# A change to a kernel

A Trainium2 kernel in raw Bass. Each change is traced through the code before it is run; then its result is given, and at the end why.

## The inputs

From the reference program:

~~~python
kernel_name = 'mk_gnn_resnorm_d1_gnn_r8_1a9384'
_drawn_inputs = setup_inputs
def setup_inputs(seed: int=0):
    np.random.seed(seed)
    _w = jnp.asarray
    def _rec_inputs():
        import jax
        import jax.numpy as jnp
        _gk = jax.random.key(seed)
        x = -0.0006008 + 1.001 * jax.random.normal(jax.random.fold_in(_gk, 1), (6250, 128), jnp.float32)
        _s = jax.random.randint(jax.random.fold_in(_gk, 2), (50000,), 0, 6250, jnp.int32)
        _d = jax.random.randint(jax.random.fold_in(_gk, 3), (50000,), 0, 6250, jnp.int32)
        _loop = jnp.arange(6250, dtype=jnp.int32)
        src = jnp.concatenate([_s, _d, _loop])
        dst = jnp.concatenate([_d, _s, _loop])
        _o = jnp.argsort(dst, stable=True)
        src = src[_o]
        dst = dst[_o]
        edge_attr_128 = 0.000167468 + 1.0002 * jax.random.normal(jax.random.fold_in(_gk, 11), (106250, 128), jnp.float32)
        return (x, src, dst, edge_attr_128)
    x, src, dst, edge_attr_128 = _rec_inputs()
    def _L0_gnn_setup():
        import jax, jax.numpy as jnp
        import numpy as np
        N_NODES = 2500
        N_EDGES = 40000
        D = 128
        LN_EPS = 1e-05
        key = jax.random.key(seed)
        k1, k2, k3, k4 = jax.random.split(key, 4)
        x = jax.random.normal(k1, (N_NODES, D), dtype=jnp.float32)
        edge_index = jax.random.randint(k2, (2, N_EDGES), 0, N_NODES, dtype=jnp.int64)
        edge_attr = jax.random.normal(k3, (N_EDGES, D), dtype=jnp.float32)
        W = jax.random.normal(k4, (3 * D, D), dtype=jnp.float32) / np.sqrt(3 * D)
        b = jnp.zeros((D,), dtype=jnp.float32)
        gamma = jnp.ones((D,), dtype=jnp.float32)
        beta = jnp.zeros((D,), dtype=jnp.float32)
        return {'x': x, 'edge_index': edge_index, 'edge_attr': edge_attr, 'W': W, 'b': b, 'gamma': gamma, 'beta': beta}
    _L0_gnn_all = _L0_gnn_setup()
    _L0_gnn_in = {k: v for k, v in _L0_gnn_all.items() if k in ('W', 'b', 'gamma', 'beta')}
    del _L0_gnn_all
    return {'x': x, 'src': src, 'dst': dst, 'edge_attr_128': edge_attr_128, 'L0_gnn_W': _L0_gnn_in['W'], 'L0_gnn_b': _L0_gnn_in['b'], 'L0_gnn_gamma': _L0_gnn_in['gamma'], 'L0_gnn_beta': _L0_gnn_in['beta']}
def setup_inputs(seed=0):
    import zlib
    import numpy as np
    out = dict(_drawn_inputs(seed))
    spreads = {'L0_gnn_b': (0.0, 0.1), 'L0_gnn_gamma': (1.0, 0.2), 'L0_gnn_beta': (0.0, 0.1)}
    factors = {}
    for name, (base, spread) in spreads.items():
        noise = np.random.default_rng([zlib.crc32(name.encode()), seed]).standard_normal(out[name].shape)
        drawn = base * np.exp(spread * noise) if base else spread * noise
        out[name] = jnp.asarray(drawn.astype(out[name].dtype))
    for name, factor in factors.items():
        out[name] = (out[name] * factor).astype(out[name].dtype)
    return out
~~~

## The kernel

This version passes the check below. Parts that the changes do not touch are left out, as marked.

~~~python
from contextlib import ExitStack
import concourse.bass as bass
from concourse import mybir
ALU = mybir.AluOpType
ACT = mybir.ActivationFunctionType
AX = mybir.AxisListType
F32 = mybir.dt.float32
BF16 = mybir.dt.bfloat16
I32 = mybir.dt.int32
P = 128
D = 128
TILES = 4
GROUP = TILES * P
RUN = GROUP // 2
ZW = D + 4
EPS = 1e-5
C_ID, C_ROW, C_TRI, C_IOTA, C_RUN, C_END = 0, P, 2 * P, 3 * P, 3 * P + 1, 3 * P + 5
def constants():
    import numpy as np
    c = np.zeros((P, C_END), np.float32)
    p = np.arange(P)
    c[:, C_ID:C_ID + P] = np.eye(P)
    c[:, C_ROW:C_ROW + P] = p[None, :] + 1
    c[:, C_TRI:C_TRI + P] = p[:, None] < p[None, :]
    c[:, C_IOTA] = p
    c[:, C_RUN:C_RUN + 4] = p[:, None] + P * np.arange(4)[None, :]
    return c
def gnn_kernel(nc, x, src, dst, edge, W, b, gamma, beta, consts, out):
    N, E = x.shape[0], edge.shape[0]
    BLOCKS = -(-N // P)
    LASTN = N - (BLOCKS - 1) * P
    PAIRS = -(-E // (2 * GROUP))
    NPAD = P * BLOCKS
    WIN_MAX = NPAD - P
    LASTE = E - (PAIRS - 1) * 2 * GROUP
    TAIL = LASTE - GROUP
    RUNS = (PAIRS * 2 * GROUP + BLOCKS * (RUN - 1)) // RUN
    RUNS += -RUNS % 16
    QUADS = PAIRS // 2
    OCTS = RUNS // 16
    CLEAR = RUNS
    ZROWS = (RUNS + 1 + BLOCKS) * RUN
    CH = 7
    CHUNKS = BLOCKS // CH
    assert 0 < TAIL <= GROUP and 2 < PAIRS <= P and BLOCKS == CH * CHUNKS and CHUNKS == 7 and RUNS <= 4 * P
    assert PAIRS % 2 == 0
    TN = 2 * TILES * PAIRS
    xb_rows = nc.dram_tensor("xb_rows", [NPAD, D], F32, kind="Internal").ap()
    sorted_rows = nc.dram_tensor("sorted_rows", [ZROWS, ZW], F32, kind="Internal").ap()
    with ExitStack() as ctx:
        def sb(name, shape, dt=F32):
            return ctx.enter_context(nc.sbuf_tensor(name, shape, dt))
        def ps(name, shape, dt=F32):
            return ctx.enter_context(nc.psum_tensor(name, shape, dt))
        def sem(name):
            return ctx.enter_context(nc.semaphore(name))
        con = sb("con", [P, C_END])
# ... lines 58 to 61 left out
        total = sb("total", [P, BLOCKS, D])
        xa = sb("xa", [P, BLOCKS, D])
        sched = sb("sched", [1, 2, 4 * P], I32)
        wmean = sb("wmean", [P, 4])
        bias2 = sb("bias2", [P, 2, D])
        ones = sb("ones", [P, P])
        ones_h = sb("ones_h", [P, P], BF16)
        tri_h = sb("tri_h", [P, P], BF16)
        ident_h = sb("ident_h", [P, P], BF16)
        early = xa[:].rearrange("p b d -> p (b d)")
        ids_i = early[:, 0:4 * GROUP].bitcast(I32).rearrange("p (n e) -> p n e", n=2)
        ids_f = early[:, 4 * GROUP:8 * GROUP].rearrange("p (n e) -> p n e", n=2)
        diag = early[:, 8 * GROUP:8 * GROUP + 6 * P].rearrange("p (n s k) -> p n s k", n=3, s=2)
        low_c = early[:, 8 * GROUP + 6 * P:8 * GROUP + 6 * P + TN].bitcast(I32).rearrange("p (q s k) -> p q s k", s=2, k=TILES)
        low_h = sb("low_h", [P, 2 * GROUP], BF16)
        high_h = sb("high_h", [P, 2 * GROUP], BF16)
        src_i = sb("src_i", [P, PAIRS, 2, TILES], I32)
        dst_i = sb("dst_i", [P, PAIRS, 2, TILES], I32)
        place = sb("place", [P, PAIRS, 2, TILES])
        block_h = sb("block_h", [P, TN], BF16)
        member = sb("member", [P, BLOCKS, TN], BF16)
        span = sb("span", [P, 4, 2])
        win_f = sb("win_f", [P, PAIRS, 2])
        win_i = sb("win_i", [P, 2 * PAIRS], I32)
        flags = sb("flags", [P, 2, 2 * PAIRS + 4], I32)
        count_f = sb("count_f", [P, BLOCKS])
        count_i = sb("count_i", [P, 2, BLOCKS], I32)
        runs = sb("runs", [P, BLOCKS])
        ends = sb("ends", [P, BLOCKS])
        past_end = sb("past_end", [P, 4, BLOCKS])
        run_cols = sb("run_cols", [P, 3, 4])
        fill_a = sb("fill_a", [P, BLOCKS])
        fill_b = sb("fill_b", [P, BLOCKS])
        fill_i = sb("fill_i", [P, BLOCKS], I32)
        clear = sb("clear", [P, 2 * ZW])
        work = sb("work", [P, 4 * CH * D])
        x_now = work[:, 0:2 * CH * D].rearrange("p (s j d) -> p s j d", s=2, d=D)
        xb_now = work[:, 2 * CH * D:4 * CH * D].rearrange("p (s j d) -> p s j d", s=2, d=D)
        xT = sb("xT", [P, 2, TILES, P])
        ea = work[:, 0 * GROUP:2 * GROUP].rearrange("p (s k d) -> p s k d", s=2, k=TILES)
        eaT = work[:, 2 * GROUP:4 * GROUP].rearrange("p (s k d) -> p s k d", s=2, k=TILES)
# ... lines 103 to 105 left out
        zrow = sb("zrow", [P, 4, TILES, ZW])
# ... lines 107 to 126 left out
        pD = ps("pD", [P, GROUP])
        pH = [ps(f"pH{s}", [P, TILES, D]) for s in range(2)]
        pM = ps("pM", [P, TILES, D])
        pS = ps("pS", [P, GROUP])
        pR = ps("pR", [P, GROUP])
        pX = ps("pX", [P, TILES, P])
# ... lines 133 to 137 left out
        ident = con[:, C_ID:C_ID + P]
# ... lines 139 to 143 left out
        total_in = sem("total_in")
        ids_in = sem("ids_in")
        pads_set = sem("pads_set")
        clear_set = sem("clear_set")
# ... lines 148 to 152 left out
        spans_spread = sem("spans_spread")
        windows_ready = sem("windows_ready")
        members_ready = sem("members_ready")
        counted = sem("counted")
        runs_found = sem("runs_found")
        runs_turned = sem("runs_turned")
        sched_ready = sem("sched_ready")
        filled = sem("filled")
        x_turned = sem("x_turned")
        xT_copied = sem("xT_copied")
        node_done = [sem(f"node_done{i}") for i in range(4)]
        node_kept = [sem(f"node_kept{i}") for i in range(4)]
        xb_out = [sem(f"xb_out{s}") for s in range(2)]
        ea_in = [sem(f"ea_in{s}") for s in range(2)]
        window_in = [sem(f"window_in{s}") for s in range(2)]
# ... lines 168 to 201 left out
        stored = [sem(f"stored{s}") for s in range(2)]
        def past(at, n):
            return not isinstance(at, int) or at >= n
        def run_quads(eng, step, load=None):
            def four(q):
                if load:
                    load(q)
                for s in range(4):
                    step(q, s)
            four(0)
            with eng.Fori(1, QUADS - 1) as q:
                four(q)
            four(QUADS - 1)
        def run_octs(eng, step, load=None):
            def eight(q):
                for s in range(8):
                    if load and s % 4 == 0:
                        load(2 * q + s // 4)
                    step(q, s)
            eight(0)
            with eng.Fori(1, OCTS - 1) as q:
                eight(q)
            eight(OCTS - 1)
        def shift(q, s, n, steps, width):
            at, slot = (s + n) // width, (s + n) % width
            if isinstance(q, int):
                return (q + at, slot) if 0 <= q + at < steps else None
            return (q if at == 0 else q + at), slot
        def registers(eng, name, n):
            regs = [eng.alloc_register(f"{name}{i}") for i in range(n)]
            def load(table, at, most):
                eng.load(regs, table[0:1, bass.ds(at, n)])
                return [eng.snap(reg, min_val=0, max_val=most) for reg in regs]
            return load
        def run_chunks(eng, step):
            step(0, 0)
            step(1, 1)
            with eng.Fori(1, CHUNKS // 2) as i:
                step(2 * i, 0)
                step(2 * i + 1, 1)
            step(CHUNKS - 1, 0)
        BATCHES = ((0, TILES), (TILES, CH))
        BANKS = ((0, 2), (2, 4), (4, 6), (6, 7))
        node_bank = (pS[:], pD[:], pM[:].rearrange("p k d -> p (k d)"), pT[:].rearrange("p k j -> p (k j)"))
        def column(table, q, s):
            return table[:, bass.ds(2 * q + s // 2, 1), s % 2, :].rearrange("p a k -> p (a k)")
        block = ctx.enter_context(nc.Block())
        @block.sync
        def _(sp):
            sp.dma_start(con[:], consts).then_inc(con_in, 16)
            sp.dma_start(w[:], W.rearrange("(c k) n -> k c n", k=P)).then_inc(small_in, 16)
            for row, to in ((b, bias2[:, 0, :]), (gamma, gamma_b[:]), (beta, beta_b[:])):
                sp.dma_start(to, row.rearrange("(a d) -> a d", a=1).to_broadcast([P, D])).then_inc(small_in, 16)
            sp.wait_ge(pads_set, 1)
            full = PAIRS - 1
            for n, ids in enumerate((src, dst)):
# ... lines 258 to 262 left out
            for c in range(CHUNKS):
                slot, b0 = c % 2, c * CH
                if c >= 2:
                    sp.wait_ge(x_turned, 2 * (c - 1))
                whole = min(CH, BLOCKS - 1 - b0)
                sp.dma_start(x_now[:, slot, 0:whole, :], x[b0 * P:(b0 + whole) * P, :].rearrange("(j p) d -> p j d", p=P)
                             ).then_inc(x_in[slot], 32 if whole == CH else 16)
                if whole < CH:
                    sp.dma_start(x_now[0:LASTN, slot, whole, :], x[(b0 + whole) * P:N, :]).then_inc(x_in[slot], 16)
            sp.wait_ge(pads_set, 2)
            sp.dma_start(total[:, 0:BLOCKS - 1, :], x[0:(BLOCKS - 1) * P, :].rearrange("(j p) d -> p j d", p=P)
                         ).then_inc(total_in, 16)
            sp.dma_start(total[0:LASTN, BLOCKS - 1, :], x[(BLOCKS - 1) * P:N, :]).then_inc(total_in, 16)
            sp.wait_ge(clear_set, 1)
            sp.dma_start(sorted_rows[CLEAR * RUN:(CLEAR + 1) * RUN, :].rearrange("(p k) d -> p (k d)", p=P), clear[:]
                         ).then_inc(filled, 16)
            sp.wait_ge(sched_ready, 1)
            with sp.Fori(0, BLOCKS) as i:
                at = sp.value_load(fill_i[0:1, bass.ds(i, 1)], min_val=0, max_val=ZROWS - RUN)
                sp.dma_start(sorted_rows[bass.ds(at, RUN), :].rearrange("(p k) d -> p (k d)", p=P), clear[:]
                             ).then_inc(filled, 16)
            sp.wait_ge(xb_out[0], 16 * (CHUNKS - CHUNKS // 2))
            sp.wait_ge(xb_out[1], 16 * (CHUNKS // 2))
            sp.wait_ge(windows_ready, 1)
            def load_edges(q, s):
                g, pair, h = 4 * q + s, 2 * q + s // 2, s % 2
                if past(g, 2):
                    sp.wait_ge(ea_turned, g - 1)
                if isinstance(q, int) and g == 2 * PAIRS - 1:
# ... lines 292 to 294 left out
                    if TAIL % TILES:
                        sp.dma_start(ea[pt:pt + 1, h, 0:TAIL % TILES, :],
                                     edge[at + pt * TILES:E, :].rearrange("(p k) d -> p k d", p=1)).then_inc(ea_in[h], 16)
                else:
                    sp.dma_start(ea[:, h, :, :], edge[bass.ds(g * GROUP, GROUP), :].rearrange("(p k) d -> p k d", k=TILES)
                                 ).then_inc(ea_in[h], 16)
                if past(g, 2):
                    sp.wait_ge(h_ready, g - 1)
                sp.dma_start(window[:, h, :], xb_rows[bass.ds(starts[s], P), :]).then_inc(window_in[h], 16)
            load_starts = registers(sp, "start", 4)
            starts = []
            def starts_of(q):
                starts[:] = load_starts(win_i, 4 * q, WIN_MAX)
            run_quads(sp, load_edges, starts_of)
            for s in range(4):
                sp.wait_ge(sorted_out[s], 16 * TILES * QUADS)
            load_firsts = registers(sp, "first", 8)
            firsts = []
            def firsts_of(n):
                firsts[:] = load_firsts(sched[:, 1, :], 8 * n, CLEAR * RUN)
            def load_sorted(q, s):
                g, r = 8 * q + s, s % 4
                if past(g, 4):
                    sp.wait_ge(h2_ready, g - 3)
                for u in range(2):
                    sp.dma_start(zrow[:, r, 2 * u:2 * u + 2, :].rearrange("p k d -> p (k d)"),
                                 sorted_rows[bass.ds(firsts[2 * r + u], RUN), :].rearrange("(p k) d -> p (k d)", p=P)
                                 ).then_inc(z_in[r], 16)
            run_octs(sp, load_sorted, firsts_of)
            for c in range(CHUNKS):
# ... lines 325 to 327 left out
                sp.dma_start(out[b0 * P:(b0 + whole) * P, :].rearrange("(j p) d -> p j d", p=P), result[:, slot, 0:whole, :]
                             ).then_inc(stored[slot], 32 if whole == CH else 16)
                if whole < CH:
                    sp.dma_start(out[(b0 + whole) * P:N, :], result[0:LASTN, slot, whole, :]).then_inc(stored[slot], 16)
            sp.wait_ge(stored[0], 32 * (CHUNKS - CHUNKS // 2))
            sp.wait_ge(stored[1], 32 * (CHUNKS // 2))
        @block.gpsimd
        def _(pool):
            pool.memset(ids_i[:, 0, :], NPAD - 1)
            pool.memset(ids_i[:, 1, :], N - 1).then_inc(pads_set, 1)
            pool.memset(total[:, BLOCKS - 1, :], 0.0).then_inc(pads_set, 1)
            pool.memset(clear[:], 0.0).then_inc(clear_set, 1)
            def store_xb(c, slot):
                for i in range(4):
                    pool.wait_ge(node_kept[i], c + 1)
                pool.dma_start(xb_rows[bass.ds(c * CH * P, CH * P), :].rearrange("(j p) d -> p j d", p=P),
                               xb_now[:, slot, :, :]).then_inc(xb_out[slot], 16)
            run_chunks(pool, store_xb)
            pool.wait_ge(xb_out[0], 16 * (CHUNKS - CHUNKS // 2))
            pool.wait_ge(xb_out[1], 16 * (CHUNKS // 2))
            pool.wait_ge(windows_ready, 1)
            pool.wait_ge(filled, 16 * (BLOCKS + 1))
            outside_count = pool.alloc_register("outside_count")
            pool.reg_mov(outside_count, 0)
            load_flags = registers(pool, "outside", 4)
            outside = []
            def flags_of(q):
                outside[:] = load_flags(flags[:, 1, :], 4 * q + 4, 1)
            def gather(q, s, flag):
                g, h = 4 * q + s, s % 2
# ... lines 358 to 370 left out
            def scatter(q, s):
                g = 4 * q + s
                pool.wait_ge(row_ready, g + 1)
                pool.wait_ge(rows_kept, g + 1)
                pool.sem_inc(pool_go, 1)
                for k in range(TILES):
                    pool.indirect_dma_start(sorted_rows, bass.IndirectOffsetOnAxis(ap=row_now[s][:, k:k + 1], axis=0),
                                            zrow[:, s, k, :], None).then_inc(sorted_out[s], 16)
            def first_step(q, s):
                nxt = shift(q, s, 1, QUADS, 4)
                if nxt:
                    gather(*nxt, outside[s])
                scatter(q, s)
            gather(0, 0, pool.value_load(flags[0:1, 0, 0:1], min_val=0, max_val=1))
            run_quads(pool, first_step, flags_of)
            def build_src(q, s):
                g, r = 8 * q + s, s % 4
                pool.wait_ge(z_in[r], 32 * (2 * q + s // 4 + 1))
                if past(g, 8):
                    pool.wait_ge(summed, g - 7)
                pool.sem_inc(pool_go, 1)
                for k in range(TILES):
                    ins = pool.tensor_scalar(hotT[:, s, k, :], row_1, zrow[:, r, k, D:D + 1], None, ALU.is_equal)
                ins.then_inc(hotT_built, 1)
            run_octs(pool, build_src)
        @block.vector
        def _(dve):
            count = [0]
            def link(ins):
                count[0] += 1
                ins.then_inc(dve_step, 1)
                dve.wait_ge(dve_step, count[0])
            dve.memset(zrow[:], 0.0)
            dve.memset(flags[:], 0)
            dve.memset(ones[:], 1.0)
            dve.memset(ones_h[:], 1.0)
            dve.memset(eps[:], EPS)
            link(dve.memset(bias2[:, 1, :], 0.0))
            dve.wait_ge(small_in, 64)
            for c in range(3):
                dve.tensor_reduce(wmean[:, c:c + 1], w[:, c, :], AX.X, ALU.add)
            link(dve.tensor_reduce(wmean[:, 3:4], bias2[:, 0, :], AX.X, ALU.add))
            link(dve.tensor_scalar(wmean[:], wmean[:], 1.0 / D, None, ALU.mult))
            for c in range(3):
                dve.tensor_scalar(w[:, c, :], w[:, c, :], wmean[:, c:c + 1], None, ALU.subtract)
            dve.tensor_scalar(bias2[:, 0, :], bias2[:, 0, :], wmean[:, 3:4], None, ALU.subtract)
            dve.wait_ge(con_in, 16)
            dve.tensor_copy(tri_h[:], con[:, C_TRI:C_TRI + P])
            dve.tensor_copy(ident_h[:], ident).then_inc(weights_ready, 1)
            dve.wait_ge(weights_ready, 1)
            dve.wait_ge(ids_in, 16 * 6)
# ... lines 422 to 436 left out
            dve.nop().then_inc(ids_split, 1)
            for n, to in enumerate((src_i, dst_i)):
                for s in range(2):
                    dve.wait_ge(cols_turned, 2 * n + s + 1)
                    dve.tensor_copy(to[:, :, s, :], pH[s][:, :, 0:PAIRS].rearrange("p k q -> p q k")).then_inc(cols_read, 1)
            dve.wait_ge(cols_read, 4)
            dve.wait_ge(spans_spread, 1)
            dve.tensor_scalar(win_f[:], pM[:, 0:2, 0:PAIRS].rearrange("p s q -> p q s"), iota, None, ALU.add)
            dve.tensor_copy(win_i[:].rearrange("p (q s) -> p q s", s=2), pM[:, 2:4, 0:PAIRS].rearrange("p s q -> p q s"))
            for n, skip in enumerate((0, 3)):
                ins = dve.tensor_copy(flags[:, n, skip:skip + 2 * PAIRS].rearrange("p (q s) -> p q s", s=2),
                                      pT[:, 0:2, 0:PAIRS].rearrange("p s q -> p q s"))
            link(ins)
            dve.nop().then_inc(windows_ready, 1)
            link(dve.tensor_scalar(low_c, src_i[:], P - 1, None, ALU.bitwise_and))
            dve.tensor_scalar(place[:], low_c, 1.0, None, ALU.add)
            link(dve.tensor_tensor(src_i[:], src_i[:], low_c, ALU.subtract))
            link(dve.tensor_scalar(block_h[:], src_i[:].rearrange("p q s k -> p (q s k)"), 1.0 / P, 1.0, ALU.mult, ALU.add))
            with dve.Fori(0, CHUNKS) as i:
                for j in range(CH):
                    dve.tensor_scalar(member[:, bass.ds(i * CH + j, 1), :].rearrange("p a t -> p (a t)"), block_h[:],
                                      con[:, bass.ds(i * CH + j + C_ROW, 1)], None, ALU.is_equal).then_inc(members_ready, 1)
            def keep(c, slot):
                if past(c, 2):
                    dve.wait_ge(xb_out[slot], 8 * (c - slot))
                for i, (a, z) in enumerate(BANKS):
                    dve.wait_ge(node_done[i], c + 1)
                    got = node_bank[i][:, 0:(z - a) * 2 * D].rearrange("p (j n d) -> p j n d", n=2, d=D)
                    dve.tensor_tensor(xa[:, bass.ds(c * CH + a, z - a), :], got[:, :, 0, :],
                                      bias2[:, 0:1, :].to_broadcast([P, z - a, D]), ALU.add)
                    dve.tensor_copy(xb_now[:, slot, a:z, :], got[:, :, 1, :]).then_inc(node_kept[i], 1)
            run_chunks(dve, keep)
            dve.wait_ge(counted, 1)
            link(dve.tensor_reduce(count_f[:], pS[:, 0:BLOCKS * 2 * TILES].rearrange("p (b t) -> p b t", b=BLOCKS),
                                   AX.X, ALU.add))
            link(dve.tensor_scalar(count_i[:, 0, :], count_f[:], float(RUN - 1), None, ALU.add))
            link(dve.tensor_scalar(count_i[:, 1, :], count_i[:, 0, :], RUN.bit_length() - 1, None, ALU.logical_shift_right))
            link(dve.tensor_copy(runs[:], count_i[:, 1, :]))
            link(dve.tensor_tensor_scan(ends[:], ones[:, 0:BLOCKS], runs[:], 0.0, ALU.mult, ALU.add))
            link(dve.tensor_tensor(fill_a[:], ends[:], runs[:], ALU.subtract))
            link(dve.tensor_scalar(free_row[:], fill_a[0:1, :], float(RUN), None, ALU.mult))
            link(dve.tensor_scalar(fill_a[:], ends[:], float(RUN), -float(RUN), ALU.mult, ALU.add))
            link(dve.tensor_scalar(fill_b[:], con[:, C_ROW:C_ROW + BLOCKS], float(RUN), float(CLEAR * RUN), ALU.mult, ALU.add))
            link(dve.tensor_tensor(fill_b[:], fill_b[:], fill_a[:], ALU.subtract))
            link(dve.scalar_tensor_tensor(fill_b[:], runs[:], 0.0, fill_b[:], ALU.is_equal, ALU.mult))
            link(dve.tensor_tensor(fill_i[:], fill_a[:], fill_b[:], ALU.add))
            for i in range(4):
                ins = dve.tensor_scalar(past_end[:, i, :], ends[:], con[:, C_RUN + i:C_RUN + i + 1], None, ALU.is_le)
            link(ins)
            link(dve.tensor_reduce(run_cols[:, 2, :], past_end[:], AX.X, ALU.add))
            link(dve.tensor_scalar(run_cols[:, 0, :], run_cols[:, 2, :], BLOCKS - 1.0, None, ALU.min))
            link(dve.tensor_scalar(run_cols[:, 2, :], run_cols[:, 2, :], float(BLOCKS), None, ALU.is_ge))
            number = con[:, C_RUN:C_RUN + 4]
            link(dve.tensor_scalar(run_cols[:, 1, :], number, -float(RUN), float(CLEAR * RUN), ALU.mult, ALU.add))
            link(dve.tensor_tensor(run_cols[:, 1, :], run_cols[:, 1, :], run_cols[:, 2, :], ALU.mult))
            dve.scalar_tensor_tensor(run_cols[:, 1, :], number, float(RUN), run_cols[:, 1, :], ALU.mult, ALU.add
                                     ).then_inc(runs_found, 1)
            dve.wait_ge(runs_turned, 1)
            dve.tensor_copy(sched[:, 0, :], pD[0:1, :])
            dve.tensor_copy(sched[:, 1, :], pS[0:1, :]).then_inc(sched_ready, 1)
            dve.wait_ge(sched_ready, 1)
            def place_rows(q, s):
                g = 4 * q + s
                dve.wait_ge(free_found, g + 1)
                dve.tensor_copy(free_row[:], next_rows[0:1, TILES, :]).then_inc(free_kept, 1)
                if past(g, 1):
                    dve.wait_ge(row_found, g)
                dve.tensor_tensor(chosen[:], next_rows[:, 0:TILES, :],
                                  member[:, :, bass.ds(g * TILES, TILES)].rearrange("p b k -> p k b"),
                                  ALU.mult).then_inc(chosen_ready, 1)
                dve.wait_ge(chosen_ready, g + 1)
                if past(g, 1):
                    dve.wait_ge(row_ready, g)
                dve.tensor_reduce(row_f[:], chosen[:], AX.X, ALU.add).then_inc(row_found, 1)
                dve.wait_ge(row_found, g + 1)
                if past(q, 1):
                    dve.wait_ge(sorted_out[s], 16 * TILES * q)
                dve.tensor_copy(row_now[s][:], row_f[:]).then_inc(row_ready, 1)
            def build(q, s):
                g, pair, h = 4 * q + s, 2 * q + s // 2, s % 2
                dve.wait_ge(dst_spread, g + 1)
                if past(g, 2):
                    dve.wait_ge(h_ready, g - 1)
                dve.tensor_scalar(hot[:, h, :, :], pD[:].rearrange("p (j k) -> p k j", k=TILES),
                                  win_f[:, bass.ds(pair, 1), h], None, ALU.is_equal).then_inc(hot_built, 1)
            def ids(q, s):
                g = 4 * q + s
                if past(g, 2):
                    dve.wait_ge(settled, g - 1)
                dve.tensor_copy(dst_now[s % 2][:], column(dst_i, q, s)).then_inc(gather_ready, 1)
            load_flags = registers(dve, "apart", 4)
            outside = []
            def flags_of(q):
                outside[:] = load_flags(flags[:, 0, :], 4 * q, 1)
            def keep_rows(q, s):
                g, h = 4 * q + s, s % 2
                if past(q, 1):
                    dve.wait_ge(sorted_out[s], 16 * TILES * q)
                dve.tensor_copy(zrow[:, s, :, D:D + 1].rearrange("p k a -> p (k a)"), column(place, q, s))
                with dve.If(outside[s]):
                    dve.wait_ge(h_ready, g + 1)
                    dve.wait_ge(settled, g + 1)
                    dve.tensor_tensor(zrow[:, s, :, 0:D], pH[h][:], gat[:, h, :, :], ALU.add).then_inc(rows_kept, 1)
                with dve.Else():
                    dve.wait_ge(h_ready, g + 1)
                    dve.tensor_copy(zrow[:, s, :, 0:D], pH[h][:]).then_inc(rows_kept, 1)
            def first_step(q, s):
                nxt = shift(q, s, 1, QUADS, 4)
                if nxt:
                    build(*nxt)
                    ids(*nxt)
                keep_rows(q, s)
                if nxt:
                    place_rows(*nxt)
            for slot in range(2):
                dve.wait_ge(xb_out[slot], 16 * ((CHUNKS + 1 - slot) // 2))
            ids(0, 0)
            build(0, 0)
            place_rows(0, 0)
            run_quads(dve, first_step, flags_of)
            def join(q, s):
                g, r = 8 * q + s, s % 4
                dve.wait_ge(z_in[r], 32 * (2 * q + s // 4 + 1))
                dve.wait_ge(xa_picked, g + 1)
                dve.tensor_tensor(h_bank[r], h_bank[r], zrow[:, r, :, 0:D], ALU.add).then_inc(h2_ready, 1)
            def scale(q, s):
                g, r = 8 * q + s, s % 4
                dve.wait_ge(std_ready, g + 1)
                dve.reciprocal(rstd[:, r, :], std[:, r, :]).then_inc(rstd_ready, 1)
                dve.wait_ge(rstd_ready, g + 1)
                for k in range(TILES):
                    ins = dve.scalar_tensor_tensor(h_bank[r][:, k, :], h_bank[r][:, k, :], rstd[:, r, k:k + 1], gamma_b[:],
                                                   ALU.mult, ALU.mult)
                ins.then_inc(scaled, 1)
                dve.wait_ge(scaled, g + 1)
                dve.tensor_tensor(h_bank[r], h_bank[r], beta_b[:].unsqueeze(1).to_broadcast([P, TILES, D]), ALU.add
                                  ).then_inc(shifted, 1)
            def add_sums(q, s, at):
                g = 8 * q + s
                dve.wait_ge(summed, g + 1)
                for u in range(2):
                    rows = total[:, bass.ds(at[u], 1), :].rearrange("p a d -> p (a d)")
                    if past(g, 1) or u:
                        dve.wait_ge(added, 2 * g + u)
                    dve.tensor_tensor(rows, sum_bank[s % 2][:, u, :], rows, ALU.add).then_inc(added, 1)
            load_blocks = registers(dve, "into", 8)
            into = []
            def blocks_of(n):
                if past(n, 1):
                    into[:] = load_blocks(sched[:, 0, :], 8 * n - 8, BLOCKS - 1)
            def second_step(q, s):
                if shift(q, s, -4, OCTS, 8):
                    add_sums(*shift(q, s, -4, OCTS, 8), into[2 * (s % 4):2 * (s % 4) + 2])
                join(q, s)
                if shift(q, s, -1, OCTS, 8):
                    scale(*shift(q, s, -1, OCTS, 8))
            dve.wait_ge(total_in, 32)
            run_octs(dve, second_step, blocks_of)
            scale(OCTS - 1, 7)
# ... lines 596 to 610 left out
                                         ).then_inc(fin_scale, 1)
        @block.scalar
        def _(act):
            def xT_copy(c, slot):
                for i, (a, z) in enumerate(BATCHES):
                    act.wait_ge(x_turned, 2 * c + i + 1)
                    if past(c, 1):
                        for m in range(4):
                            act.wait_ge(node_done[m], c)
                    act.copy(xT[:, i, 0:z - a, :], pH[i][:, 0:z - a, :]).then_inc(xT_copied, 1)
            run_chunks(act, xT_copy)
            def eaT_copy(q, s):
                g = 4 * q + s
                act.wait_ge(ea_turned, g + 1)
                if past(g, 2):
                    act.wait_ge(h_ready, g - 1)
                act.copy(eaT[:, s % 2, :, :], pT[:]).then_inc(eaT_copied, 1)
            run_quads(act, eaT_copy)
            def hot_copy(q, s):
                g, r = 8 * q + s, s % 4
                act.wait_ge(hotT_turned, g + 1)
                if past(g, 4):
                    act.wait_ge(xa_picked, g - 3)
                act.copy(hot2[:, r, :, :], turn_bank[s % 2]).then_inc(hot2_copied, 1)
            def deviation(q, s):
                g, r = 8 * q + s, s % 4
                act.wait_ge(h2_ready, g + 1)
                for k in range(TILES):
                    ins = act.activation(squared[:, s % 2, k, :], h_bank[r][:, k, :], ACT.Square,
                                         accum_out=squares[:, r, k:k + 1])
                ins.then_inc(squares_done, 1)
                act.wait_ge(squares_done, g + 1)
                act.activation(std[:, r, :], squares[:, r, :], ACT.Sqrt, bias=eps[:], scale=1.0 / D).then_inc(std_ready, 1)
            def relu(q, s):
                g, r = 8 * q + s, s % 4
                act.wait_ge(shifted, g + 1)
                if past(g, 4):
                    act.wait_ge(summed, g - 3)
                act.activation(msg[:, r, :, :], h_bank[r], ACT.Relu).then_inc(msg_ready, 1)
            def second_step(q, s):
                if shift(q, s, 1, OCTS, 8):
                    hot_copy(*shift(q, s, 1, OCTS, 8))
                deviation(q, s)
                if shift(q, s, -1, OCTS, 8):
                    relu(*shift(q, s, -1, OCTS, 8))
            hot_copy(0, 0)
            run_octs(act, second_step)
            relu(OCTS - 1, 7)
            for c in range(CHUNKS):
                slot, js = c % 2, slice(c * CH, (c + 1) * CH)
                act.wait_ge(fin_var, c + 1)
                act.activation(sdev[:, js], moments[:, js, 1], ACT.Sqrt, bias=eps[:], scale=1.0).then_inc(fin_std, 1)
                act.wait_ge(fin_scale, c + 1)
                if c >= 2:
                    act.wait_ge(stored[slot], 32 * (c // 2))
                for j in range(c * CH, (c + 1) * CH):
                    ins = act.activation(result[:, slot, j - c * CH, :], total[:, j, :], ACT.Identity,
                                         bias=offset[:, j:j + 1], scale=rdev[:, j:j + 1])
                ins.then_inc(fin_done, 1)
        @block.tensor
        def _(pe):
# ... lines 672 to 688 left out
            def node_step(c, slot):
                pe.wait_ge(x_in[slot], 16 * (c - slot) + 32)
                for i, (a, z) in enumerate(BATCHES):
                    if past(c, 1):
                        pe.wait_ge(xT_copied, 2 * c - 1 + i)
                    for j in range(a, z):
                        ins = pe.transpose(pH[i][:, j - a, :], x_now[:, slot, j, :], ident)
                    ins.then_inc(x_turned, 1)
                for m, (a, z) in enumerate(BANKS):
                    pe.wait_ge(xT_copied, 2 * c + (1 if z <= TILES else 2))
                    if past(c, 1):
                        pe.wait_ge(node_kept[m], c)
                    for j in range(a, z):
                        i = 0 if j < TILES else 1
                        ins = pe.matmul(node_bank[m][:, (j - a) * 2 * D:(j - a + 1) * 2 * D], xT[:, i, j - BATCHES[i][0], :],
                                        w[:, 0:2, :].rearrange("p n d -> p (n d)"), start=True, stop=True)
                    ins.then_inc(node_done[m], 1)
            run_chunks(pe, node_step)
            pe.wait_ge(members_ready, BLOCKS)
            pe.wait_ge(node_kept[0], CHUNKS)
            every = pS[:, 0:BLOCKS * 2 * TILES].rearrange("p (b t) -> p b t", b=BLOCKS)
            def tally(q, start, stop):
                return pe.matmul(every, ones_h[:], member[:, :, bass.ds(q * 2 * TILES, 2 * TILES)], start=start, stop=stop)
            tally(0, True, False)
            with pe.Fori(1, PAIRS - 1) as q:
                tally(q, False, False)
            tally(PAIRS - 1, False, True).then_inc(counted, 1)
            pe.wait_ge(runs_found, 1)
            for n, to in enumerate((pD, pS)):
                pe.wait_ge(node_kept[n], CHUNKS)
                for i in range(4):
                    ins = pe.matmul(to[0:1, i * P:(i + 1) * P], run_cols[:, n, i:i + 1], ident, start=True, stop=True)
            ins.then_inc(runs_turned, 1)
            pe.wait_ge(sched_ready, 1)
            for m in range(4):
                pe.wait_ge(node_kept[m], CHUNKS)
            def front(q, s):
                g, pair, h = 4 * q + s, 2 * q + s // 2, s % 2
                tail = isinstance(q, int) and g == 2 * PAIRS - 1 and TAIL % TILES
                if past(g, 1):
                    pe.wait_ge(hot_built, g)
                pick = ident_h[0:PAIRS, bass.ds(pair, 1)].to_broadcast([PAIRS, P])
# ... lines 731 to 752 left out
            def products(q, s):
                g, pair, h = 4 * q + s, 2 * q + s // 2, s % 2
                pe.wait_ge(eaT_copied, g + 1)
                pe.wait_ge(hot_built, g + 1)
                pe.wait_ge(window_in[h], 16 * (pair + 1))
                if past(g, 2):
                    pe.wait_ge(rows_kept, g - 1)
                for k in range(TILES):
                    pe.matmul(pH[h][:, k, :], eaT[:, h, k, :], w[:, 2, :], start=True, stop=False)
                    ins = pe.matmul(pH[h][:, k, :], hot[:, h, k, :], window[:, h, :], start=False, stop=True)
                ins.then_inc(h_ready, 1)
            def first_step(q, s):
                nxt = shift(q, s, 1, QUADS, 4)
                products(q, s)
                if nxt:
                    front(*nxt)
                    free_rows(*nxt)
# ... lines 770 to 772 left out
            def turn_hot(q, s):
                g = 8 * q + s
                pe.wait_ge(hotT_built, g + 1)
                if past(g, 2):
                    pe.wait_ge(hot2_copied, g - 1)
                for k in range(TILES):
                    ins = pe.transpose(turn_bank[s % 2][:, k, :], hotT[:, s, k, :], ident)
                ins.then_inc(hotT_turned, 1)
            def pick_xa(q, s, at):
                g, r = 8 * q + s, s % 4
                pe.wait_ge(hot2_copied, g + 1)
                if past(g, 4):
                    pe.wait_ge(msg_ready, g - 3)
                for u in range(2):
                    for k in (2 * u, 2 * u + 1):
                        ins = pe.matmul(h_bank[r][:, k, :], hot2[:, r, k, :],
                                        xa[:, bass.ds(at[u], 1), :].rearrange("p a d -> p (a d)"), start=True, stop=True)
                ins.then_inc(xa_picked, 1)
            def sum_up(q, s):
                g, r = 8 * q + s, s % 4
                pe.wait_ge(msg_ready, g + 1)
                if past(g, 2):
                    pe.wait_ge(added, 2 * g - 2)
                for u in range(2):
                    for k in (2 * u, 2 * u + 1):
                        ins = pe.matmul(sum_bank[s % 2][:, u, :], hotT[:, s, k, :], msg[:, r, k, :], start=(k == 2 * u),
                                        stop=(k == 2 * u + 1))
                ins.then_inc(summed, 1)
            load_blocks = registers(pe, "of", 8)
            of = []
            def blocks_of(n):
                of[:] = load_blocks(sched[:, 0, :], 8 * n, BLOCKS - 1)
            def second_step(q, s):
                pick_xa(q, s, of[2 * (s % 4):2 * (s % 4) + 2])
                if shift(q, s, 1, OCTS, 8):
                    turn_hot(*shift(q, s, 1, OCTS, 8))
                if shift(q, s, -2, OCTS, 8):
                    sum_up(*shift(q, s, -2, OCTS, 8))
# ... lines 811 to 815 left out
def kernel(x, src, dst, edge_attr_128, L0_gnn_W, L0_gnn_b, L0_gnn_gamma, L0_gnn_beta):
# ... lines 817 to 824 left out
    for name, a in named.items():
        a = _np.ascontiguousarray(a)
        arrays[f"in_{name}"] = a
        args.append(nc.dram_tensor(f"in_{name}", a.shape, _mybir.dt.from_np(a.dtype), kind="ExternalInput").ap())
    args.append(nc.dram_tensor("out_0", x.shape, _mybir.dt.float32, kind="ExternalOutput").ap())
# ... lines 830 to 833 left out
~~~

## The check

Each version is built for the chip and then run in the instruction-level simulator with its race detector on. The run must end, and the outputs must be finite and agree with the reference within bounds. A version can fail by a data race, a semaphore race, a deadlock, NaN or inf, wrong values, a read of memory that it has not written, or a refusal by the build. The simulator fills memory that was never written with NaN and refuses most reads of bytes that still belong to an earlier tile.

## Change 1, to the kernel above

~~~diff
--- before.py
+++ after.py
@@ -68,7 +68,7 @@
         ones_h = sb("ones_h", [P, P], BF16)
         tri_h = sb("tri_h", [P, P], BF16)
         ident_h = sb("ident_h", [P, P], BF16)
-        early = xa[:].rearrange("p b d -> p (b d)")
+        early = total[:].rearrange("p b d -> p (b d)")
         ids_i = early[:, 0:4 * GROUP].bitcast(I32).rearrange("p (n e) -> p n e", n=2)
         ids_f = early[:, 4 * GROUP:8 * GROUP].rearrange("p (n e) -> p n e", n=2)
         diag = early[:, 8 * GROUP:8 * GROUP + 6 * P].rearrange("p (n s k) -> p n s k", n=3, s=2)
@@ -84,7 +84,7 @@
         win_f = sb("win_f", [P, PAIRS, 2])
         win_i = sb("win_i", [P, 2 * PAIRS], I32)
         flags = sb("flags", [P, 2, 2 * PAIRS + 4], I32)
-        count_f = sb("count_f", [P, BLOCKS])
+        count_p = sb("count_p", [P, BLOCKS])
         count_i = sb("count_i", [P, 2, BLOCKS], I32)
         runs = sb("runs", [P, BLOCKS])
         ends = sb("ends", [P, BLOCKS])
@@ -156,6 +156,7 @@
         counted = sem("counted")
         runs_found = sem("runs_found")
         runs_turned = sem("runs_turned")
+        fills_ready = sem("fills_ready")
         sched_ready = sem("sched_ready")
         filled = sem("filled")
         x_turned = sem("x_turned")
@@ -245,6 +246,17 @@
         node_bank = (pS[:], pD[:], pM[:].rearrange("p k d -> p (k d)"), pT[:].rearrange("p k j -> p (k j)"))
         def column(table, q, s):
             return table[:, bass.ds(2 * q + s // 2, 1), s % 2, :].rearrange("p a k -> p (a k)")
+        def clear_runs(eng, name, first, count):
+            load_fills = registers(eng, name, 4)
+            with eng.Fori(0, count // 4) as i:
+                for at in load_fills(fill_i, i * 4 + first, ZROWS - RUN):
+                    eng.dma_start(sorted_rows[bass.ds(at, RUN), :].rearrange("(p k) d -> p (k d)", p=P), clear[:]
+                                  ).then_inc(filled, 16)
+            for i in range(first + count // 4 * 4, first + count):
+                at = eng.value_load(fill_i[0:1, i:i + 1], min_val=0, max_val=ZROWS - RUN)
+                eng.dma_start(sorted_rows[bass.ds(at, RUN), :].rearrange("(p k) d -> p (k d)", p=P), clear[:]
+                              ).then_inc(filled, 16)
+        FILLS_SP = BLOCKS // 8 * 4
         block = ctx.enter_context(nc.Block())
         @block.sync
         def _(sp):
@@ -269,18 +281,11 @@
                              ).then_inc(x_in[slot], 32 if whole == CH else 16)
                 if whole < CH:
                     sp.dma_start(x_now[0:LASTN, slot, whole, :], x[(b0 + whole) * P:N, :]).then_inc(x_in[slot], 16)
-            sp.wait_ge(pads_set, 2)
-            sp.dma_start(total[:, 0:BLOCKS - 1, :], x[0:(BLOCKS - 1) * P, :].rearrange("(j p) d -> p j d", p=P)
-                         ).then_inc(total_in, 16)
-            sp.dma_start(total[0:LASTN, BLOCKS - 1, :], x[(BLOCKS - 1) * P:N, :]).then_inc(total_in, 16)
             sp.wait_ge(clear_set, 1)
             sp.dma_start(sorted_rows[CLEAR * RUN:(CLEAR + 1) * RUN, :].rearrange("(p k) d -> p (k d)", p=P), clear[:]
                          ).then_inc(filled, 16)
-            sp.wait_ge(sched_ready, 1)
-            with sp.Fori(0, BLOCKS) as i:
-                at = sp.value_load(fill_i[0:1, bass.ds(i, 1)], min_val=0, max_val=ZROWS - RUN)
-                sp.dma_start(sorted_rows[bass.ds(at, RUN), :].rearrange("(p k) d -> p (k d)", p=P), clear[:]
-                             ).then_inc(filled, 16)
+            sp.wait_ge(fills_ready, 1)
+            clear_runs(sp, "sp_fill", 0, FILLS_SP)
             sp.wait_ge(xb_out[0], 16 * (CHUNKS - CHUNKS // 2))
             sp.wait_ge(xb_out[1], 16 * (CHUNKS // 2))
             sp.wait_ge(windows_ready, 1)
@@ -306,6 +311,10 @@
             def starts_of(q):
                 starts[:] = load_starts(win_i, 4 * q, WIN_MAX)
             run_quads(sp, load_edges, starts_of)
+            sp.wait_ge(pads_set, 2)
+            sp.dma_start(total[:, 0:BLOCKS - 1, :], x[0:(BLOCKS - 1) * P, :].rearrange("(j p) d -> p j d", p=P)
+                         ).then_inc(total_in, 16)
+            sp.dma_start(total[0:LASTN, BLOCKS - 1, :], x[(BLOCKS - 1) * P:N, :]).then_inc(total_in, 16)
             for s in range(4):
                 sp.wait_ge(sorted_out[s], 16 * TILES * QUADS)
             load_firsts = registers(sp, "first", 8)
@@ -335,14 +344,17 @@
         def _(pool):
             pool.memset(ids_i[:, 0, :], NPAD - 1)
             pool.memset(ids_i[:, 1, :], N - 1).then_inc(pads_set, 1)
-            pool.memset(total[:, BLOCKS - 1, :], 0.0).then_inc(pads_set, 1)
             pool.memset(clear[:], 0.0).then_inc(clear_set, 1)
+            pool.memset(flags[:], 0)
+            pool.memset(zrow[:], 0.0).then_inc(clear_set, 1)
             def store_xb(c, slot):
                 for i in range(4):
                     pool.wait_ge(node_kept[i], c + 1)
                 pool.dma_start(xb_rows[bass.ds(c * CH * P, CH * P), :].rearrange("(j p) d -> p j d", p=P),
                                xb_now[:, slot, :, :]).then_inc(xb_out[slot], 16)
             run_chunks(pool, store_xb)
+            pool.wait_ge(members_ready, 1)
+            pool.memset(total[:, BLOCKS - 1, :], 0.0).then_inc(pads_set, 1)
             pool.wait_ge(xb_out[0], 16 * (CHUNKS - CHUNKS // 2))
             pool.wait_ge(xb_out[1], 16 * (CHUNKS // 2))
             pool.wait_ge(windows_ready, 1)
@@ -400,8 +412,6 @@
                 count[0] += 1
                 ins.then_inc(dve_step, 1)
                 dve.wait_ge(dve_step, count[0])
-            dve.memset(zrow[:], 0.0)
-            dve.memset(flags[:], 0)
             dve.memset(ones[:], 1.0)
             dve.memset(ones_h[:], 1.0)
             dve.memset(eps[:], EPS)
@@ -443,6 +453,7 @@
             dve.wait_ge(spans_spread, 1)
             dve.tensor_scalar(win_f[:], pM[:, 0:2, 0:PAIRS].rearrange("p s q -> p q s"), iota, None, ALU.add)
             dve.tensor_copy(win_i[:].rearrange("p (q s) -> p q s", s=2), pM[:, 2:4, 0:PAIRS].rearrange("p s q -> p q s"))
+            dve.wait_ge(clear_set, 2)
             for n, skip in enumerate((0, 3)):
                 ins = dve.tensor_copy(flags[:, n, skip:skip + 2 * PAIRS].rearrange("p (q s) -> p q s", s=2),
                                       pT[:, 0:2, 0:PAIRS].rearrange("p s q -> p q s"))
@@ -455,21 +466,10 @@
             with dve.Fori(0, CHUNKS) as i:
                 for j in range(CH):
                     dve.tensor_scalar(member[:, bass.ds(i * CH + j, 1), :].rearrange("p a t -> p (a t)"), block_h[:],
-                                      con[:, bass.ds(i * CH + j + C_ROW, 1)], None, ALU.is_equal).then_inc(members_ready, 1)
-            def keep(c, slot):
-                if past(c, 2):
-                    dve.wait_ge(xb_out[slot], 8 * (c - slot))
-                for i, (a, z) in enumerate(BANKS):
-                    dve.wait_ge(node_done[i], c + 1)
-                    got = node_bank[i][:, 0:(z - a) * 2 * D].rearrange("p (j n d) -> p j n d", n=2, d=D)
-                    dve.tensor_tensor(xa[:, bass.ds(c * CH + a, z - a), :], got[:, :, 0, :],
-                                      bias2[:, 0:1, :].to_broadcast([P, z - a, D]), ALU.add)
-                    dve.tensor_copy(xb_now[:, slot, a:z, :], got[:, :, 1, :]).then_inc(node_kept[i], 1)
-            run_chunks(dve, keep)
+                                      con[:, bass.ds(i * CH + j + C_ROW, 1)], None, ALU.is_equal, ALU.add,
+                                      accum_out=count_p[:, bass.ds(i * CH + j, 1)]).then_inc(members_ready, 1)
             dve.wait_ge(counted, 1)
-            link(dve.tensor_reduce(count_f[:], pS[:, 0:BLOCKS * 2 * TILES].rearrange("p (b t) -> p b t", b=BLOCKS),
-                                   AX.X, ALU.add))
-            link(dve.tensor_scalar(count_i[:, 0, :], count_f[:], float(RUN - 1), None, ALU.add))
+            link(dve.tensor_scalar(count_i[:, 0, :], pR[:, 0:BLOCKS], float(RUN - 1), None, ALU.add))
             link(dve.tensor_scalar(count_i[:, 1, :], count_i[:, 0, :], RUN.bit_length() - 1, None, ALU.logical_shift_right))
             link(dve.tensor_copy(runs[:], count_i[:, 1, :]))
             link(dve.tensor_tensor_scan(ends[:], ones[:, 0:BLOCKS], runs[:], 0.0, ALU.mult, ALU.add))
@@ -479,7 +479,7 @@
             link(dve.tensor_scalar(fill_b[:], con[:, C_ROW:C_ROW + BLOCKS], float(RUN), float(CLEAR * RUN), ALU.mult, ALU.add))
             link(dve.tensor_tensor(fill_b[:], fill_b[:], fill_a[:], ALU.subtract))
             link(dve.scalar_tensor_tensor(fill_b[:], runs[:], 0.0, fill_b[:], ALU.is_equal, ALU.mult))
-            link(dve.tensor_tensor(fill_i[:], fill_a[:], fill_b[:], ALU.add))
+            dve.tensor_tensor(fill_i[:, 0:BLOCKS], fill_a[:], fill_b[:], ALU.add).then_inc(fills_ready, 1)
             for i in range(4):
                 ins = dve.tensor_scalar(past_end[:, i, :], ends[:], con[:, C_RUN + i:C_RUN + i + 1], None, ALU.is_le)
             link(ins)
@@ -492,8 +492,8 @@
             dve.scalar_tensor_tensor(run_cols[:, 1, :], number, float(RUN), run_cols[:, 1, :], ALU.mult, ALU.add
                                      ).then_inc(runs_found, 1)
             dve.wait_ge(runs_turned, 1)
-            dve.tensor_copy(sched[:, 0, :], pD[0:1, :])
-            dve.tensor_copy(sched[:, 1, :], pS[0:1, :]).then_inc(sched_ready, 1)
+            dve.tensor_copy(sched[:, 0, :], pX[0:1, :, :].rearrange("a k j -> a (k j)"))
+            dve.tensor_copy(sched[:, 1, :], pR[0:1, :]).then_inc(sched_ready, 1)
             dve.wait_ge(sched_ready, 1)
             def place_rows(q, s):
                 g = 4 * q + s
@@ -614,11 +614,21 @@
             def xT_copy(c, slot):
                 for i, (a, z) in enumerate(BATCHES):
                     act.wait_ge(x_turned, 2 * c + i + 1)
-                    if past(c, 1):
-                        for m in range(4):
-                            act.wait_ge(node_done[m], c)
                     act.copy(xT[:, i, 0:z - a, :], pH[i][:, 0:z - a, :]).then_inc(xT_copied, 1)
-            run_chunks(act, xT_copy)
+            def keep(c, slot):
+                if past(c, 2):
+                    act.wait_ge(xb_out[slot], 8 * (c - slot))
+                for i, (a, z) in enumerate(BANKS):
+                    act.wait_ge(node_done[i], c + 1)
+                    got = node_bank[i][:, 0:(z - a) * 2 * D].rearrange("p (j n d) -> p j n d", n=2, d=D)
+                    act.copy(xa[:, bass.ds(c * CH + a, z - a), :], got[:, :, 0, :])
+                    act.copy(xb_now[:, slot, a:z, :], got[:, :, 1, :]).then_inc(node_kept[i], 1)
+            def node_step(c, slot):
+                xT_copy(c, slot)
+                keep(c, slot)
+            run_chunks(act, node_step)
+            act.wait_ge(fills_ready, 1)
+            clear_runs(act, "act_fill", FILLS_SP, BLOCKS - FILLS_SP)
             def eaT_copy(q, s):
                 g = 4 * q + s
                 act.wait_ge(ea_turned, g + 1)
@@ -700,24 +710,19 @@
                         pe.wait_ge(node_kept[m], c)
                     for j in range(a, z):
                         i = 0 if j < TILES else 1
-                        ins = pe.matmul(node_bank[m][:, (j - a) * 2 * D:(j - a + 1) * 2 * D], xT[:, i, j - BATCHES[i][0], :],
-                                        w[:, 0:2, :].rearrange("p n d -> p (n d)"), start=True, stop=True)
+                        to = node_bank[m][:, (j - a) * 2 * D:(j - a + 1) * 2 * D]
+                        pe.matmul(to, xT[:, i, j - BATCHES[i][0], :], w[:, 0:2, :].rearrange("p n d -> p (n d)"),
+                                  start=True, stop=False)
+                        ins = pe.matmul(to, ones[0:1, :], bias2[0:1, :, :].rearrange("p n d -> p (n d)"),
+                                        start=False, stop=True)
                     ins.then_inc(node_done[m], 1)
             run_chunks(pe, node_step)
             pe.wait_ge(members_ready, BLOCKS)
-            pe.wait_ge(node_kept[0], CHUNKS)
-            every = pS[:, 0:BLOCKS * 2 * TILES].rearrange("p (b t) -> p b t", b=BLOCKS)
-            def tally(q, start, stop):
-                return pe.matmul(every, ones_h[:], member[:, :, bass.ds(q * 2 * TILES, 2 * TILES)], start=start, stop=stop)
-            tally(0, True, False)
-            with pe.Fori(1, PAIRS - 1) as q:
-                tally(q, False, False)
-            tally(PAIRS - 1, False, True).then_inc(counted, 1)
+            pe.matmul(pR[:, 0:BLOCKS], ones[:], count_p[:], start=True, stop=True).then_inc(counted, 1)
             pe.wait_ge(runs_found, 1)
-            for n, to in enumerate((pD, pS)):
-                pe.wait_ge(node_kept[n], CHUNKS)
+            for n, to in enumerate((pX[0:1, :, :].rearrange("a k j -> a (k j)"), pR[0:1, :])):
                 for i in range(4):
-                    ins = pe.matmul(to[0:1, i * P:(i + 1) * P], run_cols[:, n, i:i + 1], ident, start=True, stop=True)
+                    ins = pe.matmul(to[:, i * P:(i + 1) * P], run_cols[:, n, i:i + 1], ident, start=True, stop=True)
             ins.then_inc(runs_turned, 1)
             pe.wait_ge(sched_ready, 1)
             for m in range(4):
~~~

### Trace

1. Hunks in order.
 - `early` moves from `xa` to `total`, so `ids_i`, `ids_f`, `diag` and `low_c` now lie in `total`.
 - `count_f` becomes `count_p`, same shape. A semaphore `fills_ready` is added.
 - `clear_runs` and `FILLS_SP` are added. SP and ACT share the clearing DMAs into `sorted_rows`, all incrementing `filled`.
 - SP loads `total` after `run_quads` instead of before the fills.
 - Pool takes the memsets of `flags` and `zrow` (`clear_set` reaches 2). Its memset of `total`'s last block comes later, behind `members_ready`.
 - DVE loses those memsets and waits `clear_set` 2. The member ops gain `accum_out`, `keep` leaves DVE, counts come from `pR`, and `sched` from `pX` and `pR`.
 - ACT gains `keep` and 25 fills, and loses its `node_done` waits.
 - PE adds the bias by a second matmul. The tally loop becomes one matmul into `pR`, and the run columns go to `pX` and `pR`.

2. Sizes. E=106250 gives PAIRS=104 and TN=832. N=6250 gives BLOCKS=49, CHUNKS=7, LASTN=106. `early` needs 8*512+6*128+832=5696 floats, and `total` has 49*128=6272. The view fits. The last block is 6144..6271, so Pool's later memset does not touch `early` at all.

3. Can the DMA into `total[:, 0:48]` overwrite live early data? It waits `pads_set` 2. That comes from Pool's memset after `pool.wait_ge(members_ready, 1)`. The first member op follows the linked ops on `low_c`, then the linked `block_h`. `ids_f` and `diag` feed PE results that DVE already waited for (`cols_turned` 4, `spans_spread` 1). The ids DMAs were awaited by `ids_in`. The DMA is therefore behind every printed user; lines 422 to 436 precede it on DVE. DVE reads `total` only after `total_in` 32, the full sum of two DMAs.

4. Does the later `pads_set` 2 create a cycle? Pool needs `run_chunks(pool, store_xb)`, fed by ACT, then `members_ready` 1 from DVE, which waits on neither. SP reaches its wait after `run_quads`, by which time Pool must already have passed it to scatter. SP's early wait is for `pads_set` 1, met only by the ids memset. No cycle.

5. Pool memsets. `clear` brings `clear_set` to 1; `flags` then `zrow` brings it to 2. The Trainium skill (GPSIMD Engine Reference) warns that consecutive Pool instructions are no barrier between cores, yet an instruction completes only when all eight cores signal, and each core begins its share of the next after finishing this one. Completion of the `zrow` memset thus covers `flags`. DVE waits 2 before its copy into `flags`, and writes `zrow` only in `keep_rows`, later. Pool's own flag loads come after `windows_ready`.

6. The extra DVE wait stands between reading `pM` and reading `pT`. Could PE write `pT` for chunk 0 first? The guarding PE wait would be in lines 672 to 688, left out and unchanged. PE at c=0 has no printed wait here before or after the change, and the reads keep their place before `windows_ready`. Nothing printed weakens it; Pool's memsets have no wait before them, so no hang.

7. Member ops: `block_h` is_equal with `ALU.add` and `accum_out=count_p[:, ds(i*CH+j,1)]`. i=0 covers columns 0..6, i=3 covers 21..27, i=6 covers 42..48, so all 49 are written. The accumulator is fp32 with sums up to 832, exact. With `scalar2` None, `op1` serves as the reducing op; the Trainium skill does not say how this call spells it, but a tensor_scalar with accumulator output exists. This is the remaining build question.

8. PE waits `members_ready` 49, then `ones`ᵀ·`count_p` puts the sum over partitions in every row of `pR[:, 0:49]`. The old tally summed the same member entries over pairs, tiles and partitions. Totals match exactly. `ones` was written before `weights_ready`. DVE reads `pR` in a linked op, and PE overwrites `pR` only after `runs_found`.

9. Run columns: `pX[0:1]` flattens to [1,512], and `pR[0:1]` is [1,512]. Four 128-column groups each finish before the next begins, so clearing the bank's bits loses nothing. DVE copies both before `sched_ready`, and PE proceeds to `front` only after it. The removed `node_kept` waits guarded `pD` and `pS`, no longer written here; the four `node_kept` waits before `front` remain.

10. Node phase, c=0. PE transposes, ACT copies `xT` twice (`xT_copied` 2), PE runs its matmuls, ACT keeps. At c=1 ACT rewrites `xT` without `node_done` waits. Is the WAR closed? `keep(0)` waited `node_done[i]` 1 for all four, earlier on ACT, so yes; c=3 and c=6 follow the same way. PE's c=1 matmuls need `node_kept[m]` 1, from `keep(0)`, which needs only c=0 matmuls. `xb_now` reuse: c=2 waits `xb_out[0]` 16, c=3 waits `xb_out[1]` 16, c=6 waits 48, and the matching stores depend only on earlier keeps. No cycle.

11. Bias matmul: lhsT `ones[0:1,:]` with K=1, rhs `bias2[0:1]` flattened to [1,256], output [128,256]. The first matmul has start=True, so its bits are set and the second accumulates. The next j's start clears bits of a finished group only. `bias2` is equal on every partition and row 1 is zero, so `xa` gets the bias and `xb` gets none. The last write of `bias2` lies between the writes of `w` and the `weights_ready` increment, so any wait that covered `w` covers it.

12. ACT reads `pS`, `pD`, `pM` and `pT` in `keep`. Does DVE touch those banks then? After the window reads it uses SBUF and then `pR`, `pX`. It first reads `pD` again after `dst_spread`, behind PE's `node_kept` waits. No bank conflict. `xa` is read by `pick_xa` after the same waits; ACT's FIFO puts the `xa` copy before the increment.

13. Fills. FILLS_SP=49//8*4=24. SP: i=0 columns 0..3, i=5 columns 20..23, no remainder. ACT: 24..27 up to 44..47, then column 48. `filled` gets 16*(1+24+25)=800, which is Pool's 16*(BLOCKS+1). Is ACT ordered after the memset of `clear`, lacking a `clear_set` wait? DVE waited `clear_set` 2 before producing `fills_ready`, and ACT waits that. `fill_i`, `fill_a` and `fill_b` are not rewritten. Destinations are distinct: (ends-1)*RUN for used blocks, (CLEAR+1+b)*RUN for empty ones. ACT issuing a DMA is HWDGE and legal.

14. `work` reuse: SP overwrites `ea` after all `xb_out`; DVE keeps its own waits on both before `build(0, 0)`, which covers the former `xb_now` region now written by ACT. Aliases in lines 103 to 105 are unseen.

15. Weighing. No ordering, count or value fault appears. The riskiest new access is the load of x into `total` over the early scratch, closed by `pool.wait_ge(members_ready, 1)` with `sp.wait_ge(pads_set, 2)`. The residual doubt is the builder's handling of `accum_out` on the member ops and the unseen PE wait. The forecast is a pass.

Verdict before the run: it passes the check (chance of passing: 84 in 100).

### Result

The version passed the check.

## Why change 1 passed

A near version failed with a data race:

~~~text
RaceCondition: Single-core race (core 0)
WRITE(sorted_rows) without proper synchronization with prior op WRITE(sorted_rows) that updates filled to 704, but this WRITE only waited on filled >= 0. Both are SDMA packets (numbered per (queue, engine) ring, over the whole run, in the order their producers registered them): prior is packets on HWDGE queue of Activation (qActDynamicHW) engines 0,1,2,3,4,5,6,7,8,9,10,11,12,13,14,15 (#21 on engine 0); current is packets on HWDGE queue of Activation (qActDynamicHW) engines 0,1,2,3,4,5,6,7,8,9,10,11,12,13,14,15 (#22 on engine 0): same ring (engine 0), but no packet from #21 up to (not including [cut]
[cut]
~~~

From that version to this one:

~~~diff
--- before.py
+++ after.py
@@ -93,5 +93,5 @@
         fill_a = sb("fill_a", [P, BLOCKS])
         fill_b = sb("fill_b", [P, BLOCKS])
-        fill_i = sb("fill_i", [P, BLOCKS + -BLOCKS % 8], I32)
+        fill_i = sb("fill_i", [P, BLOCKS], I32)
         clear = sb("clear", [P, 2 * ZW])
         work = sb("work", [P, 4 * CH * D])
@@ -253,6 +253,9 @@
                     eng.dma_start(sorted_rows[bass.ds(at, RUN), :].rearrange("(p k) d -> p (k d)", p=P), clear[:]
                                   ).then_inc(filled, 16)
-        FILLS = BLOCKS + -BLOCKS % 8
-        FILLS_SP = FILLS // 2
+            for i in range(first + count // 4 * 4, first + count):
+                at = eng.value_load(fill_i[0:1, i:i + 1], min_val=0, max_val=ZROWS - RUN)
+                eng.dma_start(sorted_rows[bass.ds(at, RUN), :].rearrange("(p k) d -> p (k d)", p=P), clear[:]
+                              ).then_inc(filled, 16)
+        FILLS_SP = BLOCKS // 8 * 4
         block = ctx.enter_context(nc.Block())
         @block.sync
@@ -356,5 +359,5 @@
             pool.wait_ge(xb_out[1], 16 * (CHUNKS // 2))
             pool.wait_ge(windows_ready, 1)
-            pool.wait_ge(filled, 16 * (FILLS + 1))
+            pool.wait_ge(filled, 16 * (BLOCKS + 1))
             outside_count = pool.alloc_register("outside_count")
             pool.reg_mov(outside_count, 0)
@@ -414,5 +417,4 @@
             dve.memset(eps[:], EPS)
             link(dve.memset(bias2[:, 1, :], 0.0))
-            link(dve.memset(fill_i[:], (ZROWS - RUN)))
             dve.wait_ge(small_in, 64)
             for c in range(3):
@@ -627,5 +629,5 @@
             run_chunks(act, node_step)
             act.wait_ge(fills_ready, 1)
-            clear_runs(act, "act_fill", FILLS_SP, FILLS - FILLS_SP)
+            clear_runs(act, "act_fill", FILLS_SP, BLOCKS - FILLS_SP)
             def eaT_copy(q, s):
                 g = 4 * q + s
~~~

The place most easily broken is `clear_runs`. SP and ACT issue DMAs into `sorted_rows` with no wait between two of them, so every destination must differ. Each used block clears `(ends - 1) * RUN`, and an empty block b clears `(CLEAR + 1 + b) * RUN`. These 49 places differ from each other and from `CLEAR * RUN`. With BLOCKS = 49 the last block is one over a multiple of four, and `for i in range(first + count // 4 * 4, first + count)` serves that column 48 singly.

The near version rounded up to `FILLS` = 56. It preset `fill_i` to `ZROWS - RUN`, so columns 49 to 55 all named the same rows. ACT took columns 28 to 55. The message names two ACT packets, #21 and #22, the second waiting only on `filled >= 0`. Counting ACT's fills from 0, these are likely columns 49 and 50, the first two pads. Both packets carry zeros.

The deciding rule comes from the message: a DMA write over an earlier one's bytes must be ordered after that one's completion, for instance by a wait on its semaphore; being on the same ring does not order the two writes. The DMA skill page agrees that two DMAs through one engine are not ordered. The count matches as well: 16 * (1 + 24 + 25) = 800 = `16 * (BLOCKS + 1)`. Chip behaviour is not run.

The trace in hindsight. The forecast was right. Step 13 decided it: it walked columns 0 to 23 on SP and 24 to 48 on ACT, recounted 800, and stated that the destinations are distinct, which is exactly what the near version lacked. Step 6 rested on lines left out of the PE block, and step 14 left the aliases in 103 to 105 unseen. Step 7 guessed that a `None` second scalar lets `ALU.add` act as the reducing op; the pass settles that the build and simulator accept it and that the counts come out right. The pass also shows no race at the `clear_set` wait between the `pM` and `pT` reads, in the simulator only.

To carry over. When a loop of unwaited DMA writes takes its destinations from an index table and is unrolled or split over queues, list the destination of every trip, padding entries included, and check that no two coincide, even if they carry the same bytes.
